# A change to a kernel

A Trainium2 kernel in Tile for eight cores. Each change is traced through the code before it is run; then its result is given, and at the end why.

## The inputs

From the reference program:

~~~python
kernel_name = 'mk_macaron_d1_jaxref_r8_3c8860'
_drawn_inputs = setup_float32
def setup_float32(seed: int=0):
    np.random.seed(seed)
    _w = jnp.asarray
    def _L0_attn_setup():
        import jax, jax.numpy as jnp
        import numpy as np
        D_MODEL = 128
        NUM_HEADS = 16
        D_K = D_MODEL // NUM_HEADS
        B, S = (4, 256)
        key = jax.random.key(0)
        k1, k2, k3 = jax.random.split(key, 3)
        x = jax.random.normal(k1, (B, S, D_MODEL), dtype=jnp.float32)
        w_qkv = jax.random.normal(k2, (3, NUM_HEADS, D_K, D_MODEL), dtype=jnp.float32) / np.sqrt(D_MODEL)
        w_o = jax.random.normal(k3, (D_MODEL, D_MODEL), dtype=jnp.float32) / np.sqrt(D_MODEL)
        return {'x': x, 'w_qkv': w_qkv, 'w_o': w_o}
    _L0_attn_in = _L0_attn_setup()
    def _L0_ffn_setup():
        import jax, jax.numpy as jnp
        import numpy as np
        B, S, D, F, E = (4, 256, 128, 512, 8)
        key = jax.random.key(0)
        ks = jax.random.split(key, 7)
        s1 = 1.0 / np.sqrt(D)
        s2 = 1.0 / np.sqrt(F)
        x = jax.random.normal(ks[0], (B, S, D), dtype=jnp.float32)
        W1 = jax.random.uniform(ks[1], (E, D, F), jnp.float32, -s1, s1)
        b1 = jax.random.uniform(ks[2], (E, F), jnp.float32, -s1, s1)
        W2 = jax.random.uniform(ks[3], (E, F, D), jnp.float32, -s2, s2)
        b2 = jax.random.uniform(ks[4], (E, D), jnp.float32, -s2, s2)
        Wr = jax.random.uniform(ks[5], (D, E), jnp.float32, -s1, s1)
        br = jax.random.uniform(ks[6], (E,), jnp.float32, -s1, s1)
        return {'x': x, 'W1': W1, 'b1': b1, 'W2': W2, 'b2': b2, 'Wr': Wr, 'br': br}
    _L0_ffn_in = _L0_ffn_setup()
    _d = {'L0_attn_x': _L0_attn_in['x'], 'L0_attn_w_qkv': _L0_attn_in['w_qkv'], 'L0_attn_w_o': _L0_attn_in['w_o'], 'L0_ffn_W1': _L0_ffn_in['W1'], 'L0_ffn_b1': _L0_ffn_in['b1'], 'L0_ffn_W2': _L0_ffn_in['W2'], 'L0_ffn_b2': _L0_ffn_in['b2'], 'L0_ffn_Wr': _L0_ffn_in['Wr'], 'L0_ffn_br': _L0_ffn_in['br']}
    _x0 = _d['L0_attn_x']
    _d['L0_attn_x'] = jax.random.normal(jax.random.fold_in(jax.random.key(0), 1), (8, 512, 128), dtype=_x0.dtype)
    del _x0
    return _d
def setup_float32(seed=0):
    import zlib
    import numpy as np
    out = dict(_drawn_inputs(seed))
    spreads = {}
    factors = {'L0_ffn_b1': 8.0, 'L0_ffn_b2': 8.0, 'L0_ffn_br': 4.507}
    for name, (base, spread) in spreads.items():
        noise = np.random.default_rng([zlib.crc32(name.encode()), seed]).standard_normal(out[name].shape)
        drawn = base * np.exp(spread * noise) if base else spread * noise
        out[name] = jnp.asarray(drawn.astype(out[name].dtype))
    for name, factor in factors.items():
        out[name] = (out[name] * factor).astype(out[name].dtype)
    return out
def setup_inputs():
    return {k: jnp.asarray(v).astype(jnp.bfloat16) for k, v in setup_float32(0).items()}
~~~

## The kernel

This version passes the check below.

~~~python
from concourse import bass, mybir
from concourse.libnrt import PhysicalAddress, get_dma_mask_from_physical, logical_to_physical_core_id
from concourse.masks import make_identity
F32 = mybir.dt.float32
BF16 = mybir.dt.bfloat16
ACT = mybir.ActivationFunctionType
ALU = mybir.AluOpType
AX = mybir.AxisListType
CORES = 8
T, D, H, DK, E, F = 512, 128, 16, 8, 8, 512
NT = T // 128
EPS = 1e-5
EXP_SET = "natural_log_exp_and_others"
def input_shard_spec():
    return {"L0_attn_x": (("core_a", "core_b", "hbm"), None, None)}
def kernel(tc, ins, outs):
    nc = tc.nc
    out = outs[0]
    with (
        tc.sbuf_pool(name="const", bufs=1) as const,
        tc.sbuf_pool(name="work", bufs=2) as work,
        tc.sbuf_pool(name="act", bufs=4) as act,
    ):
        every = const.tile([128, CORES, NT, D], BF16, name="every")
        nc.gpsimd.memset(every[:].bitcast(mybir.dt.uint32) if hasattr(every[:], "bitcast") else every[:], 0)
        with tc.collective(replica_groups=[list(range(CORES))], shared_outs=[every[:]], sems=1) as cc:
            final = body(tc, ins, const, work, act)
            n_arr = 0
            rank0_total = None
            for arm in tc.SwitchCoreId([mybir.EngineType.Pool], n=128):
                me = arm.logical % CORES
                base = arm.logical - me
                ps = arm.pa.phys
                pd = logical_to_physical_core_id(base, arm.node_id_4, trn_type="TRN2")
                pa = PhysicalAddress.from_phys(pd)
                if me == 0:
                    total = 0
                    for r in range(1, CORES):
                        pr = logical_to_physical_core_id(base + r, arm.node_id_4, trn_type="TRN2")
                        total += bin(get_dma_mask_from_physical(pr, pd)).count("1")
                    cc.wait_entry_barrier(synchronizes=[every[:]])
                    cc.wait_inc(cc.sems[0], total, acquire=[every[:]])
                else:
                    cc.remote_dma(
                        every[:, me, :, :],
                        final[:],
                        remote_sem=cc.sems[0],
                        pid=pa.pnc,
                        routing_id=pa.rid,
                        dma_engine_mask=get_dma_mask_from_physical(ps, pd),
                    )
        nc.sync.dma_start(out=out[0, :, :].rearrange("(j p) d -> p j d", p=128), in_=final[:])
        for r in range(1, CORES):
            eng = nc.sync if r % 2 else nc.scalar
            eng.dma_start(out=out[r, :, :].rearrange("(j p) d -> p j d", p=128), in_=every[:, r, :, :])
def body(tc, ins, const, work, act):
    nc = tc.nc
    x, wqkv, wo = ins["L0_attn_x"], ins["L0_attn_w_qkv"], ins["L0_attn_w_o"]
    W1, b1, W2, b2 = ins["L0_ffn_W1"], ins["L0_ffn_b1"], ins["L0_ffn_W2"], ins["L0_ffn_b2"]
    Wr, br = ins["L0_ffn_Wr"], ins["L0_ffn_br"]
    HT = 256
    x_bf = const.tile([128, NT, D], BF16, name="x_bf")
    for i in range(2):
        nc.sync.dma_start(out=x_bf[:, 2 * i:2 * i + 2, :],
                          in_=x[0, i * HT:(i + 1) * HT, :].rearrange("(j p) d -> p j d", p=128))
    w1_sb = const.tile([D, E, 4, 128], BF16, name="w1_sb")
    wr_sb = const.tile([D, E], BF16, name="wr_sb")
    wr_raw = const.tile([D, E], BF16, name="wr_raw")
    nc.scalar.dma_start(out=wr_raw[:], in_=Wr[:, :])
    nc.scalar.dma_start(out=w1_sb[D - 1:D, :, :, :].rearrange("p e g f -> p (e g f)"),
                        in_=b1[:, :].rearrange("e f -> (e f)").unsqueeze(0))
    nc.scalar.dma_start(out=wr_sb[D - 1:D, :], in_=br[:].unsqueeze(0))
    w1_raw = const.tile([D, E, F], BF16, name="w1_raw")
    w2_sb = const.tile([128, E, 4, D], BF16, name="w2_sb")
    for q in range(4):
        es = slice(2 * q, 2 * q + 2)
        nc.sync.dma_start(out=w1_raw[:, es, :], in_=W1[es, :, :].rearrange("e d f -> d e f"))
    for q in range(4):
        es = slice(2 * q, 2 * q + 2)
        nc.sync.dma_start(out=w2_sb[:, es, :, :], in_=W2[es, :, :].rearrange("e (g p) d -> p e g d", p=128))
    b2_sb = const.tile([E, D], BF16, name="b2_sb")
    nc.scalar.dma_start(out=b2_sb[:], in_=b2[:, :])
    wqkv_rows = const.tile([128, 3, D], BF16, name="wqkv_rows")
    nc.scalar.dma_start(out=wqkv_rows[:], in_=wqkv[:, :, :, :].rearrange("q h k m -> (h k) q m"))
    wo_rows = const.tile([D, D], BF16, name="wo_rows")
    nc.scalar.dma_start(out=wo_rows[:], in_=wo[:, :])
    ident = const.tile([128, 128], BF16, name="ident")
    make_identity(nc, ident[:])
    identf = const.tile([128, 128], F32, name="identf")
    make_identity(nc, identf[:])
    drop = const.tile([128, 128], BF16, name="drop")
    nc.gpsimd.affine_select(out=drop[:], in_=ident[:], compare_op=ALU.is_ge, fill=-1.0, base=126,
                            pattern=[[0, 128]], channel_multiplier=-1)
    eps_t = const.tile([128, 1], F32, name="eps_t")
    nc.vector.memset(eps_t[:], EPS)
    xf = [const.tile([128, 2, D], BF16, name=f"xf{i}") for i in range(4)]
    for t in xf:
        nc.vector.memset(t[:, :, D - 1:D], 1.0)
    causal = const.tile([128, 128], BF16, name="causal")
    nc.gpsimd.memset(causal[:], 1.0)
    nc.gpsimd.affine_select(out=causal[:], in_=causal[:], compare_op=ALU.is_ge, fill=0.0, base=0,
                            pattern=[[1, 128]], channel_multiplier=-1)
    hmask = const.tile([128, H], F32, name="hmask")
    nc.gpsimd.memset(hmask[:], 1.0)
    nc.gpsimd.affine_select(out=hmask[:], in_=hmask[:], compare_op=ALU.is_ge, fill=0.0, base=0,
                            pattern=[[-DK, H]], channel_multiplier=1)
    nc.gpsimd.affine_select(out=hmask[:], in_=hmask[:], compare_op=ALU.is_ge, fill=0.0, base=DK - 1,
                            pattern=[[DK, H]], channel_multiplier=-1)
    order = const.tile([128, 2, E], F32, name="order")
    for e in range(E):
        nc.gpsimd.memset(order[:, :, e], float(E - e))
    mhalf = const.tile([128, 2], F32, name="mhalf")
    nc.gpsimd.memset(mhalf[:], -0.5)
    v = const.tile([128, NT, H, DK + 1], BF16, name="v")
    nc.gpsimd.memset(v[:, :, :, DK:DK + 1], 1.0)
    wqkv_t = const.tile([D, 3, D], BF16, name="wqkv_t")
    wo_t = const.tile([D, D], BF16, name="wo_t")
    q_t = [const.tile([128, HT], BF16, name=f"q_t{i}") for i in range(2)]
    qm = [[const.tile([128, HT], BF16, name=f"qm{i}_{h}") for h in range(H)] for i in range(2)]
    k_t = [const.tile([128, HT], BF16, name=f"k_t{i}") for i in range(2)]
    class Half:
        pass
    halves = [Half(), Half()]
    PE, AE, DV, PO = mybir.EngineType.PE, mybir.EngineType.Activation, mybir.EngineType.DVE, mybir.EngineType.Pool
    final = const.tile([128, NT, D], BF16, name="final")
    with (
        tc.psum_pool(name="big", bufs=2) as big,
        tc.psum_pool(name="pso", bufs=1) as pso,
        tc.psum_pool(name="psy", bufs=2) as psy,
        tc.psum_pool(name="misc", bufs=1) as misc,
        tc.manual_schedule(engines={PE, AE, DV}),
    ):
        mbank = misc.tile([128, 512], F32, name="mbank")
        def new_py():
            return psy.tile([128, 2, 2, D], F32, name="py")
        pt = mbank[:, 0:128].bitcast(BF16)
        pl = mbank[:, 128:144].rearrange("p (j e) -> p j e", j=2)
        pg = mbank[0:E, 256:512]
        def ln_stats(st, src, by_exp):
            stats = work.tile([128, 2, 6], F32, name="stats")
            st.mv = work.tile([128, 2, 2], F32, name="mv")
            for j in range(2):
                nc.vector.bn_stats(stats[:, j, :], src[j])
            for j in range(2):
                nc.vector.bn_aggr(st.mv[:, j, :], stats[:, j, :])
            st.rstd = work.tile([128, 2], F32, name="rstd")
            if by_exp:
                lnv = work.tile([128, 2], F32, name="lnv")
                nc.scalar.activation(lnv[:], st.mv[:, :, 1], ACT.Ln, bias=eps_t[:])
                nc.scalar.activation(st.rstd[:], lnv[:], ACT.Exp, scale=-0.5)
            else:
                nc.gpsimd.tensor_scalar(st.rstd[:], st.mv[:, :, 1], EPS, None, op0=ALU.add)
                nc.gpsimd.tensor_tensor(st.rstd[:], st.rstd[:], mhalf[:], op=ALU.pow)
        def ln_apply(st, src, dst):
            st.xn = dst
            w = D if dst is None else D - 1
            if dst is None:
                st.xn = work.tile([128, 2, D], BF16, name="xn")
            for j in range(2):
                nc.vector.tensor_scalar(st.xn[:, j, 0:w], src[j][:, 0:w], st.mv[:, j, 0:1], st.rstd[:, j:j + 1],
                                        op0=ALU.subtract, op1=ALU.mult)
        def ln_transpose(st):
            for j in range(2):
                nc.tensor.transpose(pt[:, j * 128:(j + 1) * 128], st.xn[:, j, :], ident[:])
            st.xnt = work.tile([D, HT], BF16, name="xnt", bufs=4)
            nc.vector.tensor_copy(st.xnt[:], pt)
        def route_logits(st):
            for j in range(2):
                nc.tensor.matmul(pl[:, j, :], st.xnt[:, j * 128:(j + 1) * 128], wr_sb[:], start=True, stop=True)
            mx = work.tile([128, 2], F32, name="mx")
            nc.vector.tensor_reduce(mx[:], pl, axis=AX.X, op=ALU.max)
            st.lm = work.tile([128, 2, E], F32, name="lm")
            nc.vector.tensor_tensor(st.lm[:], pl, mx[:].unsqueeze(2).broadcast_to([128, 2, E]), op=ALU.subtract)
        def route_exp(st, by_tanh):
            st.ex = work.tile([128, 2, E], F32, name="ex")
            if by_tanh:
                nc.scalar.activation(st.ex[:], st.lm[:], ACT.Tanh, scale=0.5)
            else:
                nc.scalar.activation(st.ex[:], st.lm[:], ACT.Exp)
            st.tw = work.tile([128, 2, E], F32, name="tw")
            nc.vector.scalar_tensor_tensor(st.tw[:], st.lm[:], 0.0, order[:], op0=ALU.is_ge, op1=ALU.mult)
            st.tm = work.tile([128, 2], F32, name="tm")
            nc.vector.tensor_reduce(st.tm[:], st.tw[:], axis=AX.X, op=ALU.max)
            nc.vector.tensor_tensor(st.tw[:], st.tw[:], st.tm[:].unsqueeze(2).broadcast_to([128, 2, E]),
                                    op=ALU.is_equal)
        def route_gate(st, by_tanh):
            if by_tanh:
                den = work.tile([128, 2, E], F32, name="den")
                nc.vector.tensor_scalar(den[:], st.ex[:], -1.0, 1.0, op0=ALU.mult, op1=ALU.add)
                nc.vector.reciprocal(den[:], den[:])
                nc.vector.scalar_tensor_tensor(st.ex[:], st.ex[:], 1.0, den[:], op0=ALU.add, op1=ALU.mult)
            sm = work.tile([128, 2], F32, name="sm")
            nc.vector.tensor_reduce(sm[:], st.ex[:], axis=AX.X, op=ALU.add)
            gt = work.tile([128, 2], F32, name="gt")
            nc.vector.reciprocal(gt[:], sm[:])
            st.gate = work.tile([128, 2, E], F32, name="gate")
            nc.vector.scalar_tensor_tensor(st.gate[:], st.tw[:], 0.5, gt[:].unsqueeze(2).broadcast_to([128, 2, E]),
                                           op0=ALU.mult, op1=ALU.mult)
        def route_bias(st):
            for j in range(2):
                nc.tensor.transpose(pg[:, j * 128:(j + 1) * 128], st.gate[:, j, :], identf[:])
            gatet = work.tile([E, HT], BF16, name="gatet")
            nc.vector.tensor_copy(gatet[:], pg[:])
            py = new_py()[:, 0, :, :]
            for j in range(2):
                nc.tensor.matmul(py[:, j, :], gatet[:, j * 128:(j + 1) * 128], b2_sb[:], start=True, stop=True)
            for j in range(2):
                nc.vector.tensor_tensor(st.acc[j][:], py[:, j, :], st.acc[j][:], op=ALU.add)
        def ffn_item(st, e, src, out=None):
            box = {}
            def front():
                ph = big.tile([128, 4, HT], F32, name="big")
                for b in range(4):
                    nc.tensor.matmul(ph[:, b, :], w1_sb[:, e, b, :], st.xnt[:], start=True, stop=True)
                ht = act.tile([128, 4, HT], BF16, name="ht")
                nc.scalar.activation(ht[:], ph[:], ACT.Gelu)
                box["ht"] = ht
            def back():
                ht = box["ht"]
                py = new_py()[:, 0, :, :]
                for j in range(2):
                    for b in range(4):
                        nc.tensor.matmul(py[:, j, :], ht[:, b, j * 128:(j + 1) * 128], w2_sb[:, e, b, :],
                                         start=(b == 0), stop=(b == 3))
                if e == 0:
                    st.acc = [work.tile([128, D], F32, name=f"acc{j}", bufs=4) for j in range(2)]
                old = src() if e == 0 else acc_of(st)
                for j in range(2):
                    dst = out[j] if out is not None and e == E - 1 else st.acc[j][:]
                    nc.vector.scalar_tensor_tensor(dst, py[:, j, :], st.gate[:, j, e:e + 1], old[j],
                                                   op0=ALU.mult, op1=ALU.add)
            return front, back
        def project(st, i):
            pq = new_py()[:].rearrange("p a b c -> p a (b c)")
            for q in range(2):
                nc.tensor.matmul(pq[:, q, :], wqkv_t[:, q, :], st.xnt[:], start=True, stop=True)
            nc.vector.tensor_copy(q_t[i][:], pq[:, 0, :])
            nc.vector.tensor_copy(k_t[i][:], pq[:, 1, :])
            pv = new_py()[:, 0, :, :]
            for j in range(2):
                nc.tensor.matmul(pv[:, j, :], st.xnt[:, j * 128:(j + 1) * 128], wqkv_t[:, 2, :], start=True, stop=True)
            nc.vector.tensor_copy(v[:, 2 * i:2 * i + 2, :, 0:DK], pv.rearrange("p j (h k) -> p j h k", k=DK))
        def head_masks(i, heads):
            for h in heads:
                eng = nc.gpsimd if h % 2 else nc.vector
                eng.tensor_scalar(qm[i][h][:], q_t[i][:], hmask[:, h:h + 1], None, op0=ALU.mult)
        def attn_items(i):
            st = halves[i]
            units = []
            if i == 0:
                units += [[(h, 0, 0, 256) for h in range(4 * c, 4 * c + 4)] for c in range(4)]
                units += [[(h, 1, 128, 128) for h in range(8 * c, 8 * c + 8)] for c in range(2)]
            else:
                units += [[(h, tt, 0, 256) for h in (2 * c, 2 * c + 1) for tt in range(2)] for c in range(8)]
                units += [[(h, 2, 0, 256) for h in range(4 * c, 4 * c + 4)] for c in range(4)]
                units += [[(h, 3, 128, 128) for h in range(8 * c, 8 * c + 8)] for c in range(2)]
            st.po = None
            items = []
            for chunk in units:
                def front(chunk=chunk):
                    w = chunk[0][3]
                    sc = big.tile([128, 4, HT], F32, name="big")
                    flat = sc[:].rearrange("p a b -> p (a b)")
                    for n, (h, tt, s0, _) in enumerate(chunk):
                        nc.tensor.matmul(flat[:, n * w:(n + 1) * w], k_t[tt // 2][:, (tt % 2) * 128:(tt % 2) * 128 + 128],
                                         qm[i][h][:, s0:s0 + w], start=True, stop=True)
                    p = act.tile([128, 4, HT], BF16, name="ht")
                    nc.scalar.activation(p[:], sc[:], ACT.Exp, scale=float(DK) ** -0.5)
                    if chunk[0][1] >= 2 * i:
                        n = len(chunk)
                        view = p[:].rearrange("p a b -> p (a b)").rearrange("p (n w) -> p n w", n=n)[:, :, 0:128]
                        nc.vector.tensor_tensor(view, view, causal[:].unsqueeze(1).broadcast_to([128, n, 128]),
                                                op=ALU.mult)
                    st.p[id(chunk)] = p
                def back(chunk=chunk):
                    w = chunk[0][3]
                    p = st.p.pop(id(chunk))[:].rearrange("p a b -> p (a b)")
                    if st.po is None:
                        st.po = pso.tile([128, 2, H, 16], F32, name="po")
                        st.first = True
                    for n, (h, tt, s0, _) in enumerate(chunk):
                        for j in range(s0 // 128, 2):
                            o = n * w + j * 128 - s0
                            nc.tensor.matmul(st.po[:, j, h, 0:DK + 1], p[:, o:o + 128], v[:, tt, h, :],
                                             start=st.first, stop=(tt == 2 * i + j), skip_group_check=True)
                            st.first = False
                st.p = getattr(st, "p", {})
                items.append((front, back))
            return items
        def attn_norm(st):
            rec = work.tile([128, 2, H], F32, name="rec")
            nc.vector.reciprocal(rec[:], st.po[:, :, :, DK])
            st.at = work.tile([128, 2, H, DK], BF16, name="at")
            nc.vector.tensor_tensor(st.at[:], st.po[:, :, :, 0:DK],
                                    rec[:].unsqueeze(3).broadcast_to([128, 2, H, DK]), op=ALU.mult)
        def attn_transpose(st):
            for j in range(2):
                nc.tensor.transpose(pt[:, j * 128:(j + 1) * 128], st.at[:, j].rearrange("p h k -> p (h k)"), ident[:])
            st.att = work.tile([128, HT], BF16, name="att")
            nc.vector.tensor_copy(st.att[:], pt)
        def attn_out(st):
            py = new_py()[:, 0, :, :]
            for j in range(2):
                nc.tensor.matmul(py[:, j, :], st.att[:, j * 128:(j + 1) * 128], wo_t[:], start=True, stop=True)
            st.x2 = [work.tile([128, D], F32, name=f"x2{j}") for j in range(2)]
            for j in range(2):
                nc.vector.tensor_tensor(st.x2[j][:], py[:, j, :], st.acc[j][:], op=ALU.add)
        def acc_of(st):
            return [t[:] for t in st.acc]
        def x2_of(st):
            return [t[:] for t in st.x2]
        def fold(q):
            pw = big.tile([128, 4, HT], F32, name="big")
            flat = pw[:].rearrange("p a b -> p (a b)")
            for i in range(2):
                nc.tensor.matmul(flat[:, i * F:(i + 1) * F], drop[:], w1_raw[:, 2 * q + i, :], start=True, stop=True)
            nc.scalar.copy(w1_sb[0:D - 1, 2 * q:2 * q + 2, :, :].rearrange("d e g p -> d (e g p)"), flat[0:D - 1, :])
        def fold_router():
            pr = mbank[:, 144:152]
            nc.tensor.matmul(pr, drop[:], wr_raw[:], start=True, stop=True)
            nc.vector.tensor_copy(wr_sb[0:D - 1, :], pr[0:D - 1, :])
        def attn_weights():
            pw = pso.tile([128, 2, H, 16], F32, name="po")
            flat = pw[:].rearrange("p a b c -> p (a b c)")[:, 0:256].bitcast(BF16)
            for q in range(3):
                nc.tensor.transpose(flat[:, q * 128:(q + 1) * 128], wqkv_rows[:, q, :], ident[:])
            nc.tensor.transpose(flat[:, 384:512], wo_rows[:], ident[:])
            nc.vector.tensor_copy(wqkv_t[:].rearrange("m q k -> m (q k)"), flat[:, 0:384])
            nc.vector.tensor_copy(wo_t[:], flat[:, 384:512])
        nc.scalar.preload_act_table_set(EXP_SET)
        x0 = [[x_bf[:, 2 * i + j, :] for j in range(2)] for i in range(2)]
        for i in range(2):
            ln_stats(halves[i], x0[i], True)
        nc.scalar.preload_act_table_set("gelu_and_others")
        for i in range(2):
            ln_apply(halves[i], x0[i], xf[i])
            ln_transpose(halves[i])
        fold_router()
        fold(0)
        fold(1)
        A, B = halves
        items = []
        side = {}
        items += [ffn_item(A, e, lambda: x0[0]) for e in range(E)]
        items += [ffn_item(B, e, lambda: x0[1]) for e in range(E)]
        n_a = len(items)
        items += attn_items(0)
        n_b = len(items)
        items += attn_items(1)
        n_c = len(items)
        A2, B2 = Half(), Half()
        items += [ffn_item(A2, e, lambda: x2_of(A), [final[:, j, :] for j in range(2)]) for e in range(E)]
        n_d = len(items)
        items += [ffn_item(B2, e, lambda: x2_of(B), [final[:, 2 + j, :] for j in range(2)]) for e in range(E)]
        def at(step, fn):
            side.setdefault(step, []).append(fn)
        def qkv_side(i, s):
            st = halves[i]
            at(s, lambda: ln_stats(st, acc_of(st), i == 1))
            at(s + 1, lambda: ln_apply(st, acc_of(st), None))
            at(s + 2, lambda: ln_transpose(st))
            at(s + 3, lambda: project(st, i))
            if i == 0:
                for n in range(2):
                    at(s + 4 + n, lambda n=n: head_masks(i, range(8 * n, 8 * n + 8)))
            else:
                at(s + 3, lambda: head_masks(i, range(0, 4)))
                for n in range(3):
                    at(s + 4 + n, lambda n=n: head_masks(i, range(4 * n + 4, 4 * n + 8)))
        def route_side(st, s, by_tanh):
            at(s, lambda: route_logits(st))
            at(s, lambda: route_exp(st, by_tanh))
            at(s + 1, lambda: route_gate(st, by_tanh))
        def post_side(st, st2, s, i):
            at(s, lambda: attn_norm(st))
            at(s + 1, lambda: attn_transpose(st))
            at(s + 2, lambda: attn_out(st))
            at(s + 2, lambda: ln_stats(st2, x2_of(st), i == 0))
            at(s + 3, lambda: ln_apply(st2, x2_of(st), xf[2 + i]))
            at(s + 4, lambda: ln_transpose(st2))
            route_side(st2, s + 5, i == 1)
        route_side(A, 0, True)
        at(0, lambda: fold(2))
        at(1, lambda: fold(3))
        at(4, attn_weights)
        at(5, lambda: route_bias(A))
        route_side(B, 6, True)
        qkv_side(0, 9)
        at(11, lambda: route_bias(B))
        qkv_side(1, 17)
        post_side(A, A2, n_b + 1, 0)
        at(n_c + 4, lambda: route_bias(A2))
        post_side(B, B2, n_c + 1, 1)
        at(n_d + 4, lambda: route_bias(B2))
        tables = {n_a: EXP_SET, n_c: "gelu_and_others"}
        for s in range(len(items) + 2):
            if s in tables:
                nc.scalar.preload_act_table_set(tables[s])
            if s < len(items):
                items[s][0]()
            if s >= 2:
                items[s - 2][1]()
            for fn in side.get(s, []):
                fn()
    return final
~~~

## The check

Each version is built for the chip and then run in the instruction-level simulator with its race detector on. The run must end, and the outputs must be finite and agree with the reference within bounds. A version can fail by a data race, a semaphore race, a deadlock, NaN or inf, wrong values, a read of memory that it has not written, or a refusal by the build. The simulator fills memory that was never written with NaN and refuses most reads of bytes that still belong to an earlier tile. Tile gives a tile its slot at its first write; tiles of one tag take their slots in the order in which the code first writes them, while other ready work may be reordered; a deadlock over slots is found when the kernel is built.

## Change 1, to the kernel above

~~~diff
--- before.py
+++ after.py
@@ -20,49 +20,57 @@
         tc.sbuf_pool(name="const", bufs=1) as const,
         tc.sbuf_pool(name="work", bufs=2) as work,
         tc.sbuf_pool(name="act", bufs=4) as act,
+        tc.manual_schedule(engines={mybir.EngineType.PE, mybir.EngineType.Activation, mybir.EngineType.DVE}),
     ):
-        every = const.tile([128, CORES, NT, D], BF16, name="every")
-        nc.gpsimd.memset(every[:].bitcast(mybir.dt.uint32) if hasattr(every[:], "bitcast") else every[:], 0)
-        with tc.collective(replica_groups=[list(range(CORES))], shared_outs=[every[:]], sems=1) as cc:
-            final = body(tc, ins, const, work, act)
-            n_arr = 0
-            rank0_total = None
-            for arm in tc.SwitchCoreId([mybir.EngineType.Pool], n=128):
-                me = arm.logical % CORES
-                base = arm.logical - me
-                ps = arm.pa.phys
-                pd = logical_to_physical_core_id(base, arm.node_id_4, trn_type="TRN2")
-                pa = PhysicalAddress.from_phys(pd)
-                if me == 0:
-                    total = 0
-                    for r in range(1, CORES):
-                        pr = logical_to_physical_core_id(base + r, arm.node_id_4, trn_type="TRN2")
-                        total += bin(get_dma_mask_from_physical(pr, pd)).count("1")
-                    cc.wait_entry_barrier(synchronizes=[every[:]])
-                    cc.wait_inc(cc.sems[0], total, acquire=[every[:]])
-                else:
-                    cc.remote_dma(
-                        every[:, me, :, :],
-                        final[:],
-                        remote_sem=cc.sems[0],
-                        pid=pa.pnc,
-                        routing_id=pa.rid,
-                        dma_engine_mask=get_dma_mask_from_physical(ps, pd),
-                    )
-        nc.sync.dma_start(out=out[0, :, :].rearrange("(j p) d -> p j d", p=128), in_=final[:])
-        for r in range(1, CORES):
-            eng = nc.sync if r % 2 else nc.scalar
-            eng.dma_start(out=out[r, :, :].rearrange("(j p) d -> p j d", p=128), in_=every[:, r, :, :])
-def body(tc, ins, const, work, act):
+        every = [const.tile([128, CORES, 2, D], BF16, name=f"every{i}") for i in range(2)]
+        for t in every:
+            nc.vector.memset(t[:].bitcast(mybir.dt.uint32), 0)
+        with tc.collective(replica_groups=[list(range(CORES))], shared_outs=[t[:] for t in every], sems=2) as cc:
+            def send(i, final):
+                for arm in tc.SwitchCoreId([mybir.EngineType.Pool], n=128):
+                    me = arm.logical % CORES
+                    base = arm.logical - me
+                    ps = arm.pa.phys
+                    pd = logical_to_physical_core_id(base, arm.node_id_4, trn_type="TRN2")
+                    pa = PhysicalAddress.from_phys(pd)
+                    if me == 0:
+                        total = 0
+                        for r in range(1, CORES):
+                            pr = logical_to_physical_core_id(base + r, arm.node_id_4, trn_type="TRN2")
+                            total += bin(get_dma_mask_from_physical(pr, pd)).count("1")
+                        if i == 0:
+                            cc.wait_entry_barrier(synchronizes=[t[:] for t in every])
+                        cc.wait_inc(cc.sems[i], total, acquire=[every[i][:]])
+                    else:
+                        cc.remote_dma(
+                            every[i][:, me, :, :],
+                            final[:],
+                            remote_sem=cc.sems[i],
+                            pid=pa.pnc,
+                            routing_id=pa.rid,
+                            dma_engine_mask=get_dma_mask_from_physical(ps, pd),
+                        )
+                rows = slice(i * 256, (i + 1) * 256)
+                nc.sync.dma_start(out=out[0, rows, :].rearrange("(p j) d -> p j d", j=2), in_=final[:])
+                nc.sync.dma_start(out=out[1:, rows, :].rearrange("r (p j) d -> p r j d", j=2),
+                                  in_=every[i][:, 1:, :, :])
+            body(tc, ins, const, work, act, every, send)
+def body(tc, ins, const, work, act, every, send):
     nc = tc.nc
     x, wqkv, wo = ins["L0_attn_x"], ins["L0_attn_w_qkv"], ins["L0_attn_w_o"]
     W1, b1, W2, b2 = ins["L0_ffn_W1"], ins["L0_ffn_b1"], ins["L0_ffn_W2"], ins["L0_ffn_b2"]
     Wr, br = ins["L0_ffn_Wr"], ins["L0_ffn_br"]
     HT = 256
-    x_bf = const.tile([128, NT, D], BF16, name="x_bf")
+    nc.scalar.preload_act_table_set(EXP_SET)
+    ident = const.tile([128, 128], BF16, name="ident")
+    make_identity(nc, ident[:])
+    drop = const.tile([128, 128], BF16, name="drop")
+    nc.gpsimd.affine_select(out=drop[:], in_=ident[:], compare_op=ALU.is_ge, fill=-1.0, base=126,
+                            pattern=[[0, 128]], channel_multiplier=-1)
+    x_bf = const.tile([128, 2, 2, D], BF16, name="x_bf")
     for i in range(2):
-        nc.sync.dma_start(out=x_bf[:, 2 * i:2 * i + 2, :],
-                          in_=x[0, i * HT:(i + 1) * HT, :].rearrange("(j p) d -> p j d", p=128))
+        nc.sync.dma_start(out=x_bf[:, i, :, :],
+                          in_=x[0, i * HT:(i + 1) * HT, :].rearrange("(p j) d -> p j d", j=2))
     w1_sb = const.tile([D, E, 4, 128], BF16, name="w1_sb")
     wr_sb = const.tile([D, E], BF16, name="wr_sb")
     wr_raw = const.tile([D, E], BF16, name="wr_raw")
@@ -72,63 +80,50 @@
     nc.scalar.dma_start(out=wr_sb[D - 1:D, :], in_=br[:].unsqueeze(0))
     w1_raw = const.tile([D, E, F], BF16, name="w1_raw")
     w2_sb = const.tile([128, E, 4, D], BF16, name="w2_sb")
-    for q in range(4):
-        es = slice(2 * q, 2 * q + 2)
+    for es in (slice(0, 2), slice(2, 4), slice(4, 8)):
         nc.sync.dma_start(out=w1_raw[:, es, :], in_=W1[es, :, :].rearrange("e d f -> d e f"))
-    for q in range(4):
-        es = slice(2 * q, 2 * q + 2)
+    for es in (slice(0, 2), slice(2, 4), slice(4, 8)):
         nc.sync.dma_start(out=w2_sb[:, es, :, :], in_=W2[es, :, :].rearrange("e (g p) d -> p e g d", p=128))
+    wqkv_rows = const.tile([128, 3, D], BF16, name="wqkv_rows")
+    nc.sync.dma_start(out=wqkv_rows[:], in_=wqkv[:, :, :, :].rearrange("q h k m -> (h k) q m"))
+    wo_rows = const.tile([D, D], BF16, name="wo_rows")
+    nc.sync.dma_start(out=wo_rows[:], in_=wo[:, :])
     b2_sb = const.tile([E, D], BF16, name="b2_sb")
-    nc.scalar.dma_start(out=b2_sb[:], in_=b2[:, :])
-    wqkv_rows = const.tile([128, 3, D], BF16, name="wqkv_rows")
-    nc.scalar.dma_start(out=wqkv_rows[:], in_=wqkv[:, :, :, :].rearrange("q h k m -> (h k) q m"))
-    wo_rows = const.tile([D, D], BF16, name="wo_rows")
-    nc.scalar.dma_start(out=wo_rows[:], in_=wo[:, :])
-    ident = const.tile([128, 128], BF16, name="ident")
-    make_identity(nc, ident[:])
+    nc.sync.dma_start(out=b2_sb[:], in_=b2[:, :])
     identf = const.tile([128, 128], F32, name="identf")
     make_identity(nc, identf[:])
-    drop = const.tile([128, 128], BF16, name="drop")
-    nc.gpsimd.affine_select(out=drop[:], in_=ident[:], compare_op=ALU.is_ge, fill=-1.0, base=126,
-                            pattern=[[0, 128]], channel_multiplier=-1)
     eps_t = const.tile([128, 1], F32, name="eps_t")
     nc.vector.memset(eps_t[:], EPS)
     xf = [const.tile([128, 2, D], BF16, name=f"xf{i}") for i in range(4)]
     for t in xf:
         nc.vector.memset(t[:, :, D - 1:D], 1.0)
-    causal = const.tile([128, 128], BF16, name="causal")
-    nc.gpsimd.memset(causal[:], 1.0)
-    nc.gpsimd.affine_select(out=causal[:], in_=causal[:], compare_op=ALU.is_ge, fill=0.0, base=0,
-                            pattern=[[1, 128]], channel_multiplier=-1)
-    hmask = const.tile([128, H], F32, name="hmask")
-    nc.gpsimd.memset(hmask[:], 1.0)
-    nc.gpsimd.affine_select(out=hmask[:], in_=hmask[:], compare_op=ALU.is_ge, fill=0.0, base=0,
-                            pattern=[[-DK, H]], channel_multiplier=1)
-    nc.gpsimd.affine_select(out=hmask[:], in_=hmask[:], compare_op=ALU.is_ge, fill=0.0, base=DK - 1,
-                            pattern=[[DK, H]], channel_multiplier=-1)
     order = const.tile([128, 2, E], F32, name="order")
     for e in range(E):
         nc.gpsimd.memset(order[:, :, e], float(E - e))
     mhalf = const.tile([128, 2], F32, name="mhalf")
     nc.gpsimd.memset(mhalf[:], -0.5)
+    hmask = const.tile([128, H, HT], BF16, name="hmask")
+    nc.gpsimd.memset(hmask[:], 1.0)
+    nc.gpsimd.affine_select(out=hmask[:], in_=hmask[:], compare_op=ALU.is_ge, fill=0.0, base=0,
+                            pattern=[[-DK, H], [0, HT]], channel_multiplier=1)
+    nc.gpsimd.affine_select(out=hmask[:], in_=hmask[:], compare_op=ALU.is_ge, fill=0.0, base=DK - 1,
+                            pattern=[[DK, H], [0, HT]], channel_multiplier=-1)
     v = const.tile([128, NT, H, DK + 1], BF16, name="v")
     nc.gpsimd.memset(v[:, :, :, DK:DK + 1], 1.0)
     wqkv_t = const.tile([D, 3, D], BF16, name="wqkv_t")
     wo_t = const.tile([D, D], BF16, name="wo_t")
     q_t = [const.tile([128, HT], BF16, name=f"q_t{i}") for i in range(2)]
-    qm = [[const.tile([128, HT], BF16, name=f"qm{i}_{h}") for h in range(H)] for i in range(2)]
+    qm = [const.tile([128, H, HT], BF16, name=f"qm{i}") for i in range(2)]
     k_t = [const.tile([128, HT], BF16, name=f"k_t{i}") for i in range(2)]
     class Half:
         pass
     halves = [Half(), Half()]
-    PE, AE, DV, PO = mybir.EngineType.PE, mybir.EngineType.Activation, mybir.EngineType.DVE, mybir.EngineType.Pool
-    final = const.tile([128, NT, D], BF16, name="final")
+    final = [const.tile([128, 2, D], BF16, name=f"final{i}") for i in range(2)]
     with (
         tc.psum_pool(name="big", bufs=2) as big,
         tc.psum_pool(name="pso", bufs=1) as pso,
         tc.psum_pool(name="psy", bufs=2) as psy,
         tc.psum_pool(name="misc", bufs=1) as misc,
-        tc.manual_schedule(engines={PE, AE, DV}),
     ):
         mbank = misc.tile([128, 512], F32, name="mbank")
         def new_py():
@@ -159,11 +154,15 @@
             for j in range(2):
                 nc.vector.tensor_scalar(st.xn[:, j, 0:w], src[j][:, 0:w], st.mv[:, j, 0:1], st.rstd[:, j:j + 1],
                                         op0=ALU.subtract, op1=ALU.mult)
-        def ln_transpose(st):
+        def ln_transpose(st, natural=False):
             for j in range(2):
                 nc.tensor.transpose(pt[:, j * 128:(j + 1) * 128], st.xn[:, j, :], ident[:])
             st.xnt = work.tile([D, HT], BF16, name="xnt", bufs=4)
-            nc.vector.tensor_copy(st.xnt[:], pt)
+            if natural:
+                nc.vector.tensor_copy(st.xnt[:].rearrange("d (p j) -> d j p", j=2),
+                                      pt.rearrange("d (j p) -> d j p", j=2))
+            else:
+                nc.vector.tensor_copy(st.xnt[:], pt)
         def route_logits(st):
             for j in range(2):
                 nc.tensor.matmul(pl[:, j, :], st.xnt[:, j * 128:(j + 1) * 128], wr_sb[:], start=True, stop=True)
@@ -196,14 +195,15 @@
             st.gate = work.tile([128, 2, E], F32, name="gate")
             nc.vector.scalar_tensor_tensor(st.gate[:], st.tw[:], 0.5, gt[:].unsqueeze(2).broadcast_to([128, 2, E]),
                                            op0=ALU.mult, op1=ALU.mult)
+        def gate_transpose(st):
+            for j in range(2):
+                nc.tensor.transpose(pg[:, j * 128:(j + 1) * 128], st.gate[:, j, :], identf[:])
+            st.gatet = work.tile([E, HT], BF16, name="gatet")
+            nc.vector.tensor_copy(st.gatet[:], pg[:])
         def route_bias(st):
-            for j in range(2):
-                nc.tensor.transpose(pg[:, j * 128:(j + 1) * 128], st.gate[:, j, :], identf[:])
-            gatet = work.tile([E, HT], BF16, name="gatet")
-            nc.vector.tensor_copy(gatet[:], pg[:])
             py = new_py()[:, 0, :, :]
             for j in range(2):
-                nc.tensor.matmul(py[:, j, :], gatet[:, j * 128:(j + 1) * 128], b2_sb[:], start=True, stop=True)
+                nc.tensor.matmul(py[:, j, :], st.gatet[:, j * 128:(j + 1) * 128], b2_sb[:], start=True, stop=True)
             for j in range(2):
                 nc.vector.tensor_tensor(st.acc[j][:], py[:, j, :], st.acc[j][:], op=ALU.add)
         def ffn_item(st, e, src, out=None):
@@ -230,20 +230,21 @@
                     nc.vector.scalar_tensor_tensor(dst, py[:, j, :], st.gate[:, j, e:e + 1], old[j],
                                                    op0=ALU.mult, op1=ALU.add)
             return front, back
-        def project(st, i):
+        def project_qk(st, i):
             pq = new_py()[:].rearrange("p a b c -> p a (b c)")
             for q in range(2):
                 nc.tensor.matmul(pq[:, q, :], wqkv_t[:, q, :], st.xnt[:], start=True, stop=True)
             nc.vector.tensor_copy(q_t[i][:], pq[:, 0, :])
             nc.vector.tensor_copy(k_t[i][:], pq[:, 1, :])
+        def project_v(st, i):
             pv = new_py()[:, 0, :, :]
             for j in range(2):
                 nc.tensor.matmul(pv[:, j, :], st.xnt[:, j * 128:(j + 1) * 128], wqkv_t[:, 2, :], start=True, stop=True)
             nc.vector.tensor_copy(v[:, 2 * i:2 * i + 2, :, 0:DK], pv.rearrange("p j (h k) -> p j h k", k=DK))
-        def head_masks(i, heads):
-            for h in heads:
-                eng = nc.gpsimd if h % 2 else nc.vector
-                eng.tensor_scalar(qm[i][h][:], q_t[i][:], hmask[:, h:h + 1], None, op0=ALU.mult)
+        def head_masks(i, c):
+            hs = slice(4 * c, 4 * c + 4)
+            nc.vector.tensor_tensor(qm[i][:, hs, :], hmask[:, hs, :],
+                                    q_t[i][:].unsqueeze(1).broadcast_to([128, 4, HT]), op=ALU.mult)
         def attn_items(i):
             st = halves[i]
             units = []
@@ -263,14 +264,14 @@
                     flat = sc[:].rearrange("p a b -> p (a b)")
                     for n, (h, tt, s0, _) in enumerate(chunk):
                         nc.tensor.matmul(flat[:, n * w:(n + 1) * w], k_t[tt // 2][:, (tt % 2) * 128:(tt % 2) * 128 + 128],
-                                         qm[i][h][:, s0:s0 + w], start=True, stop=True)
+                                         qm[i][:, h, s0:s0 + w], start=True, stop=True)
                     p = act.tile([128, 4, HT], BF16, name="ht")
                     nc.scalar.activation(p[:], sc[:], ACT.Exp, scale=float(DK) ** -0.5)
                     if chunk[0][1] >= 2 * i:
                         n = len(chunk)
                         view = p[:].rearrange("p a b -> p (a b)").rearrange("p (n w) -> p n w", n=n)[:, :, 0:128]
-                        nc.vector.tensor_tensor(view, view, causal[:].unsqueeze(1).broadcast_to([128, n, 128]),
-                                                op=ALU.mult)
+                        nc.gpsimd.affine_select(out=view, in_=view, compare_op=ALU.is_ge, fill=0.0, base=0,
+                                                pattern=[[0, n], [1, 128]], channel_multiplier=-1)
                     st.p[id(chunk)] = p
                 def back(chunk=chunk):
                     w = chunk[0][3]
@@ -297,7 +298,8 @@
             for j in range(2):
                 nc.tensor.transpose(pt[:, j * 128:(j + 1) * 128], st.at[:, j].rearrange("p h k -> p (h k)"), ident[:])
             st.att = work.tile([128, HT], BF16, name="att")
-            nc.vector.tensor_copy(st.att[:], pt)
+            nc.vector.tensor_copy(st.att[:].rearrange("d (j p) -> d j p", j=2),
+                                  pt.rearrange("d (p j) -> d j p", j=2))
         def attn_out(st):
             py = new_py()[:, 0, :, :]
             for j in range(2):
@@ -314,7 +316,8 @@
             flat = pw[:].rearrange("p a b -> p (a b)")
             for i in range(2):
                 nc.tensor.matmul(flat[:, i * F:(i + 1) * F], drop[:], w1_raw[:, 2 * q + i, :], start=True, stop=True)
-            nc.scalar.copy(w1_sb[0:D - 1, 2 * q:2 * q + 2, :, :].rearrange("d e g p -> d (e g p)"), flat[0:D - 1, :])
+            nc.scalar.copy(w1_sb[0:D - 1, 2 * q, :, :].rearrange("d g p -> d (g p)"), flat[0:D - 1, 0:F])
+            nc.vector.tensor_copy(w1_sb[0:D - 1, 2 * q + 1, :, :].rearrange("d g p -> d (g p)"), flat[0:D - 1, F:2 * F])
         def fold_router():
             pr = mbank[:, 144:152]
             nc.tensor.matmul(pr, drop[:], wr_raw[:], start=True, stop=True)
@@ -327,8 +330,7 @@
             nc.tensor.transpose(flat[:, 384:512], wo_rows[:], ident[:])
             nc.vector.tensor_copy(wqkv_t[:].rearrange("m q k -> m (q k)"), flat[:, 0:384])
             nc.vector.tensor_copy(wo_t[:], flat[:, 384:512])
-        nc.scalar.preload_act_table_set(EXP_SET)
-        x0 = [[x_bf[:, 2 * i + j, :] for j in range(2)] for i in range(2)]
+        x0 = [[x_bf[:, i, j, :] for j in range(2)] for i in range(2)]
         for i in range(2):
             ln_stats(halves[i], x0[i], True)
         nc.scalar.preload_act_table_set("gelu_and_others")
@@ -349,24 +351,20 @@
         items += attn_items(1)
         n_c = len(items)
         A2, B2 = Half(), Half()
-        items += [ffn_item(A2, e, lambda: x2_of(A), [final[:, j, :] for j in range(2)]) for e in range(E)]
+        items += [ffn_item(A2, e, lambda: x2_of(A), [final[0][:, j, :] for j in range(2)]) for e in range(E)]
         n_d = len(items)
-        items += [ffn_item(B2, e, lambda: x2_of(B), [final[:, 2 + j, :] for j in range(2)]) for e in range(E)]
+        items += [ffn_item(B2, e, lambda: x2_of(B), [final[1][:, j, :] for j in range(2)]) for e in range(E)]
         def at(step, fn):
             side.setdefault(step, []).append(fn)
         def qkv_side(i, s):
             st = halves[i]
             at(s, lambda: ln_stats(st, acc_of(st), i == 1))
             at(s + 1, lambda: ln_apply(st, acc_of(st), None))
-            at(s + 2, lambda: ln_transpose(st))
-            at(s + 3, lambda: project(st, i))
-            if i == 0:
-                for n in range(2):
-                    at(s + 4 + n, lambda n=n: head_masks(i, range(8 * n, 8 * n + 8)))
-            else:
-                at(s + 3, lambda: head_masks(i, range(0, 4)))
-                for n in range(3):
-                    at(s + 4 + n, lambda n=n: head_masks(i, range(4 * n + 4, 4 * n + 8)))
+            at(s + 2, lambda: ln_transpose(st, True))
+            at(s + 3, lambda: project_qk(st, i))
+            at(s + 4, lambda: project_v(st, i))
+            for c in range(4):
+                at(s + 4 + c, lambda c=c: head_masks(i, c))
         def route_side(st, s, by_tanh):
             at(s, lambda: route_logits(st))
             at(s, lambda: route_exp(st, by_tanh))
@@ -379,19 +377,23 @@
             at(s + 3, lambda: ln_apply(st2, x2_of(st), xf[2 + i]))
             at(s + 4, lambda: ln_transpose(st2))
             route_side(st2, s + 5, i == 1)
+        def bias_side(st, s):
+            at(s, lambda: gate_transpose(st))
+            at(s + 1, lambda: route_bias(st))
         route_side(A, 0, True)
         at(0, lambda: fold(2))
         at(1, lambda: fold(3))
         at(4, attn_weights)
-        at(5, lambda: route_bias(A))
-        route_side(B, 6, True)
+        bias_side(A, 5)
+        route_side(B, 3, True)
         qkv_side(0, 9)
-        at(11, lambda: route_bias(B))
+        bias_side(B, 14)
         qkv_side(1, 17)
         post_side(A, A2, n_b + 1, 0)
-        at(n_c + 4, lambda: route_bias(A2))
+        bias_side(A2, n_c + 3)
+        at(n_d + 1, lambda: send(0, final[0]))
         post_side(B, B2, n_c + 1, 1)
-        at(n_d + 4, lambda: route_bias(B2))
+        bias_side(B2, n_d + 4)
         tables = {n_a: EXP_SET, n_c: "gelu_and_others"}
         for s in range(len(items) + 2):
             if s in tables:
@@ -402,4 +404,4 @@
                 items[s - 2][1]()
             for fn in side.get(s, []):
                 fn()
-    return final
+        send(1, final[1])
~~~

### Trace

**Step 1. The diff, hunk by hunk.**
- `kernel`: `manual_schedule` for PE, ACT and DVE moves outside everything. `every` becomes two tiles [128, 8, 2, 128], zeroed on DVE. There are two semaphores, and `send(i, final)` holds the switch and the output DMAs.
- `body` head: the table preload, `ident` and `drop` move up. `x_bf` is [128, 2, 2, D], loaded as `(p j)`.
- Weight loads: `w1_raw` and `w2_sb` come in three slices; attention weights and `b2` go on the sync queue.
- `causal` goes away. `hmask` is BF16 [128, 16, 256]; `qm` is two tiles [128, 16, 256]; `final` is two tiles.
- `ln_transpose(natural)` and `attn_transpose` permute columns.
- `route_bias` splits into `gate_transpose` and `route_bias`; `project` splits into `project_qk` and `project_v`.
- `head_masks` is one DVE multiply per four heads. The causal mask is a Pool `affine_select` on `p`.
- `fold` splits its copy between ACT and DVE.
- Side steps move: B's routing to 3, biases to 5/6, 14/15, n_c+3/+4 and n_d+4/+5; `send(0)` at n_d+1, `send(1)` at the end.

**Step 2. Token order.** Does the permutation cancel? `"(p j) d -> p j d"` puts token 2p+j at partition p, slot j. The first `xnt` has column j*128+p = token 2p+j, and FFN, routing, gate and `acc[j]` all use that order.

For attention, `st.xnt[:].rearrange("d (p j) -> d j p", j=2)` receives `pt` at [d, j, p], so column 2p+j holds token 2p+j. Token 0 is at column 0, token 1 (j=1, p=0) at 1, token 255 at 255. Thus `q_t`, `k_t`, `v` and `po[:, j]` are in natural order, as the causal mask needs.

On the way back, `att` column j*128+p takes `pt` column 2p+j, so `attn_out` gives token 2p+j at [p, j], matching `st.acc[j]`. Both outputs use `"(p j)"` again. The order cancels at every point.

**Step 3. Causal mask.** `pattern=[[0, n], [1, 128]], channel_multiplier=-1` keeps column − partition ≥ 0: query at or after key, as the removed tile had. For (h, 0, 0, 256) n=4 and the view takes columns 0:128 of each 256; for (h, 1, 128, 128) n=8 covers everything. The operand is `p` from `act`, in SBUF, so the bar on GpSimd touching PSUM in the Trainium skill's PSUM page is not met. ACT writes `p` before it and PE reads two steps later; both are tile dependencies.

**Step 4. Head masks.** Is each head written before its scores? `hmask` keeps p−8h ≥ 0 and 8h+7−p ≥ 0, repeated over 256 columns, and heads use the same 8-row blocks.

For i=0, masks c=0..3 are at steps 13..16; n_a=16, so fronts c=0..3 are at 16..19. Front 3 reads heads 12–15, written at 16. For i=1, `project_qk` is at 20 and masks at 21..24; n_b=22. Front 0 at 22 reads heads 0,1 (written 21); front 2 at 24 reads 4,5 (written 22); front 7 at 29 reads 14,15 (written 24). `project_v` at 13 and 21 precedes its first readers, the backs at 18 and, for tt=2, later than 24. Each read follows its write.

**Step 5. Routing and bias steps.** B's `xnt` exists before the loop, so routing at 3 and gate at 4 have their input. A's gate is written at 1 and transposed at 5; its bias is added at 6, after `st.acc` appears at 2. B's `acc` appears at 10; its bias is at 15, before `ln_stats` at 17, which follows the last back.

n_c=36 and n_d=44. A2's gate is at 29, transpose at 39, bias at 40; `acc` appears at 38 and the last back is at 45. B2's gate is at 43, first needed at 46; its bias is at 49 and its last back at 53. All biases enter before the final accumulation.

**Step 6. Slots and deadlock.** `gate` has two slots: A2's third write at 29 needs A's, last read at 9; B2's at 43 needs B's, last read at 17. `gatet` is read one step after its write. `xnt` has four: A2's fifth needs A's first, last used by front 7. `acc0` and `acc1` have four tiles in four slots. `po`: weights at 4, A from 18 to `attn_norm` at 23, B first at 24. PSUM is 4+1+2+1 = 8 banks, unchanged. PE, ACT and DVE follow code order, in which every releasing read stands before the reuse.

**Step 7. `fold`.** Can ACT and DVE collide? ACT reads `flat[0:D - 1, 0:F]`, 512 fp32, one bank; DVE reads the next 512, the other bank. Both start at partition 0 and write disjoint experts, leaving row 127 to the `b1` DMA. Expert 4's weights come from `fold(2)` at step 0 and are read at 4; expert 6's from `fold(3)` at 1, read at 6. No bank is shared.

**Step 8. Operands.** Strided BF16 reads of `pt` start on element boundaries. `hmask` times a broadcast `q_t` has both SBUF inputs at partition 0. `hmask` grows to 8 KiB per partition; `causal` goes. The 4-D output DMA [128, 7, 2, 128] has contiguous j, d on both sides. Nothing here is illegal.

**Step 9. Exchange.** Is `final[0]` complete at `send(0)`? Item 43 is A2's last; its back runs at 45 = n_d+1, before the sides of that step. `send(1)` follows the loop.

Rank 0's barrier covers both tiles: `synchronizes=[t[:] for t in every]`, after both DVE memsets. Each `sems[i]` receives one DMA from each of seven cores and the wait uses the same mask sum, so separate semaphores keep the halves from filling each other's count. The full count means the data landed, in line with the Trainium skill's DMA page.

Can Pool on rank 0 block work that others need? Its last ordinary job is B2's `pow` at n_c+3 = 39, before the switch at 45. Other cores need only the barrier from rank 0. The sync queue holds only output DMAs by then. No cycle forms.

Whether a second `remote_dma` relies correctly on the single barrier, and whether the builder takes a Pool switch inside `manual_schedule`, lies in code not printed.

**Step 10. Activation tables.** The EXP preload stands before the first Ln/Exp. Gelu and Tanh at 0–15 and from 36 have the gelu set; A2's Exp at 28 and B's Ln at 17 have the EXP set. This agrees with the two entries of `tables`.

**Step 11. Weighing.** No fault is found in values, slots or order. The riskiest new access is the remote write of `every[1]` on rank 0, closed by the barrier naming both tiles and by `cc.wait_inc(cc.sems[i], total, acquire=[every[i][:]])`. The remaining doubt is the switch inside the manual schedule. The forecast is a pass.

Verdict before the run: it passes the check (chance of passing: 77 in 100).

### Result

The version passed the check.

## Why change 1 passed

A near version failed with a data race:

~~~text
concourse.bass_interp.WorkerRaceCondition: Worker process crashed during simulation: 1 (exit code 1)
Worker 1 raised bass_rust.RaceCondition: Multi-core race on every0_105: prior op issued by core 0, current op issued by core 5 (detected on core 0)
WRITE(every0_105) without proper synchronization with prior op WRITE(every0_105) which is core 0 Pool instruction #21, but this WRITE is only synchronized with core 0 Pool instructions through #4.
Prior Instruction I-173 :  PL Memset wait:S[DMAHOSTGEN0_88]>=16 out=[dt.uint32@every0_105_set:[[1024, 128], [1, 1024]]] mode=Const constant=0  update:S[Pool_88]++1 layer=timed_kernel
[cut]
~~~

From that version to this one:

~~~diff
--- before.py
+++ after.py
@@ -24,4 +24,6 @@
     ):
         every = [const.tile([128, CORES, 2, D], BF16, name=f"every{i}") for i in range(2)]
+        for t in every:
+            nc.vector.memset(t[:].bitcast(mybir.dt.uint32), 0)
         with tc.collective(replica_groups=[list(range(CORES))], shared_outs=[t[:] for t in every], sems=2) as cc:
             def send(i, final):
@@ -107,6 +109,4 @@
     nc.gpsimd.affine_select(out=hmask[:], in_=hmask[:], compare_op=ALU.is_ge, fill=0.0, base=DK - 1,
                             pattern=[[DK, H], [0, HT]], channel_multiplier=-1)
-    for t in every:
-        nc.gpsimd.memset(t[:].bitcast(mybir.dt.uint32), 0)
     v = const.tile([128, NT, H, DK + 1], BF16, name="v")
     nc.gpsimd.memset(v[:, :, :, DK:DK + 1], 1.0)
~~~

The easiest place to break is the zeroing of `every` on core 0, which seven peers overwrite by `cc.remote_dma`. The line that keeps it right is `nc.vector.memset(t[:].bitcast(mybir.dt.uint32), 0)`, standing before `with tc.collective(...)`.

The near version zeroed the tiles in `body`, after the collective had been opened. Its message gives core 0's Pool memset as instruction #21 and says that core 5's write to `every0_105` "is only synchronized with core 0 Pool instructions through #4". The peers' permission to write thus covered only an early point of core 0's Pool stream, and the memset came later.

The rule comes from the message and the lines that differ: where the peers wait for no later signal from the core that zeroes it, zeroing of a `shared_outs` buffer has to precede the collective's opening. `cc.wait_entry_barrier(synchronizes=[t[:] for t in every])` was in the near version too and did not order it.

The starting kernel also zeroed on `nc.gpsimd`, but before `tc.collective`, so position rather than engine explains the result. After that, rank 0's output DMAs read `every[i]` behind the count: `cc.wait_inc` itself holds no engine, but later reads of its `acquire=` buffers wait for the total, and a read after the arms waits for the largest.

The trace in hindsight. The forecast was right, but the trace credited the wrong lines with closing the main risk. Step 11 is false in "closed by the barrier naming both tiles and by `cc.wait_inc(...)`": both lines stood in the racing version; the memset's place before `tc.collective` closes it. Step 9 noted "after both DVE memsets" but rested on the barrier's place and never on the opening of the collective. Its "Other cores need only the barrier from rank 0" is false as well: in the near version that call came after the memset, #21, and core 5's write was ordered only through #4, so the peers' writes do not wait for it.

The recounts hold: 16, 22, 36 and 44 for the items, masks at 13 to 16 and 21 to 24, last backs at 45 and 53, 8 PSUM banks, 8 KiB for `hmask`.

Step 9 left the second send and the Pool switch inside `manual_schedule` to lines not printed. The pass settles both for the build and the simulator; a chip was not run.

To carry over. When the zeroing of a collective's `shared_outs` buffer moves, check that it still stands before the `tc.collective` opening; a later `wait_entry_barrier` naming the buffer did not order it against peers' writes here.
